# A change to a kernel

A Trainium2 kernel in raw Bass. Each change is traced through the code before it is run; then its result is given, and at the end why.

## The inputs

From the reference program:

~~~python
kernel_name = 'mk_xattn_ffn_d1_seqx_r4_1de65c'
~~~

The reference program's inputs, by name, type and shape:

~~~text
x: float32 [32, 128, 1024]
ctx_4096: float32 [32, 128, 1024]
L0_xattn_Wq: float32 [512, 128]
L0_xattn_Wk: float32 [512, 128]
L0_xattn_Wv: float32 [512, 128]
L0_xattn_Wo: float32 [128, 512]
L0_xattn_bo: float32 [128]
L0_xattn_g: float32 [1, 128, 1]
L0_ffn_weight_q4: int32 [16384, 32]
L0_ffn_weight_scale: float32 [16384, 1]
L0_ffn_bias: float32 [1024]
~~~

## The kernel

This version passes the check below. Parts that the changes do not touch are left out, as marked.

~~~python
from contextlib import ExitStack
import math
import concourse.bass as bass
from concourse import mybir
F32 = mybir.dt.float32
F32R = mybir.dt.float32r
I32 = mybir.dt.int32
ALU = mybir.AluOpType
ACT = mybir.ActivationFunctionType
AX_X = mybir.AxisListType.X
B, C, N = 32, 128, 1024
HEADS, DH = 8, 64
HID = HEADS * DH
P = 128
NC = N // P
JC = HID // P
HALF = N // 2
OUT, GROUP = 1024, 64
NG = N // GROUP
LN_EPS = 1e-5
NORM_MIN = 1e-12
SLOTS = NC
# ... lines 23 to 33 stand in the diff
W_ITERATIONS = (0, 1)
def t_delay(what, n):
    return {"qT": 0 if n < 6 else -1, "ss": -1, "kT": 1, "cT": 1, "xT": -2, "wT": 0}[what]
def t_jobs(t):
    jobs = []
    for i, slot in enumerate(T_ORDER):
        here = list(slot)
        if t in W_ITERATIONS:
            here.append(("wT", i))
        jobs += [(w, n) for w, n in here
                 if t is None or w == "wT" or 0 <= t + t_delay(w, n) < B]
    return jobs
def build(nc, x, ctx_in, wq, wk, wv, wo, bo, g, w_q4, w_scale, f_bias, out):
    x_d = x.rearrange("b c n -> (b c) n")
    c_d = ctx_in.rearrange("b c n -> (b c) n")
    out_d = out.rearrange("b c n -> (b c) n")
    q4_d = w_q4.rearrange("(a p g) j -> a p (g j)", p=P, g=NG)
    scale_d = w_scale.rearrange("(a p g) o -> p a (g o)", p=P, g=NG)
    with ExitStack() as stack:
# ... lines 53 to 71 left out
        cx = sb("cx", [P, N])
        c_hi, c_lo = sb("c_hi", [P, N], F32R), sb("c_lo", [P, N], F32R)
        cT = sb("cT", [P, NC, P])
        ek = sb("ek", [P, N])
        kT = sb("kT", [P, NC, HID])
# ... lines 77 to 80 left out
        m_s = scratch[:, 0:HID]
        a_n = scratch[:, HID:2 * HID].rearrange("p (j o) -> p j o", j=JC)
        r0 = scratch
        a_hi, a_lo = sb("a_hi", [P, JC, P], F32R), sb("a_lo", [P, JC, P], F32R)
# ... lines 85 to 87 left out
        nrm = sb("nrm", [P, N])
        xr = sb("xr", [P, N])
        x1b = sb("x1b", [P, N])
        xT_hi, xT_lo = sb("xT_hi", [P, NC, P], F32R), sb("xT_lo", [P, NC, P], F32R)
        q_max, q_rz = sb("q_max", [P, 2, HEADS]), sb("q_rz", [P, 4, HEADS])
        k_nmax, k_sum = sb("k_nmax", [P, JC]), sb("k_sum", [P, JC])
        k_sum8, k_rz = sb("k_sum8", [P, JC]), sb("k_rz", [P, JC])
        st1, mv1, ve1, rs1 = sb("st1", [P, 12]), sb("mv1", [P, 2]), sb("ve1", [P, 1]), sb("rs1", [P, 1])
        st2, mv2, ve2, rs2 = sb("st2", [P, 12]), sb("mv2", [P, 2]), sb("ve2", [P, 1]), sb("rs2", [P, 1])
        raw = kT
# ... lines 98 to 107 left out
        ob = psum("ob", [P, 512])
        x_loaded, ctx_loaded, res_loaded, stored = sem("x_loaded"), sem("ctx_loaded"), sem("res_loaded"), sem("stored")
# ... lines 110 to 113 left out
        q_logits, k_logits, m_ready, a_ready = sem("q_logits"), sem("k_logits"), sem("m_ready"), sem("a_ready")
        out_ready, y_ready = sem("out_ready"), sem("y_ready")
        turned = {w: sem(f"{w}_turned") for w in PER}
        taken = {w: sem(f"{w}_taken") for w in PER}
        q_exp, k_exp, qT_hi_done, xn_hi_done, c_hi_done = sem("q_exp"), sem("k_exp"), sem("qT_hi_done"), sem("xn_hi_done"), sem("c_hi_done")
        m_copied, a_hi_done, sq_done, sq_hi_done, o1_done = sem("m_copied"), sem("a_hi_done"), sem("sq_done"), sem("sq_hi_done"), sem("o1_done")
        norm_done, ln_done, r0_done, xT_hi_done = sem("norm_done"), sem("ln_done"), sem("r0_done"), sem("xT_hi_done")
        q_max_done, q_sub, q_sum_done, q_rz_done, k_max_done = sem("q_max_done"), sem("q_sub"), sem("q_sum_done"), sem("q_rz_done"), sem("k_max_done")
        k_sum8_done, k_rz_done, a_scaled, st1_done, mv1_done = sem("k_sum8_done"), sem("k_rz_done"), sem("a_scaled"), sem("st1_done"), sem("mv1_done")
        xn_done, clamped, r_done, o_scaled = sem("xn_done"), sem("clamped"), sem("r_done"), sem("o_scaled")
        st2_done, mv2_done, xn1_done, result = sem("st2_done"), sem("mv2_done"), sem("xn1_done"), sem("result")
        st_seen = sem("st_seen")
        q_scaled, xn_lo_done, c_lo_done, a_lo_done, sq_lo_done = sem("q_scaled"), sem("xn_lo_done"), sem("c_lo_done"), sem("a_lo_done"), sem("sq_lo_done")
        ve1_done, rs1_done, ve2_done, rs2_done, newton, x1_done, x1b_done = (
            sem("ve1_done"), sem("rs1_done"), sem("ve2_done"), sem("rs2_done"), sem("newton"), sem("x1_done"), sem("x1b_done"))
        def wait(eng, semaphore, per, t, delay, n):
            if isinstance(t, int) and t + delay >= B:
                return
            until(eng, semaphore, t * per + (delay * per + n))
# ... lines 133 to 135 left out
        def live(t, delay):
            return not isinstance(t, int) or 0 <= t + delay < B
# ... lines 138 to 150 left out
        def _(sp):
# ... lines 152 to 162 left out
            def iteration(t):
# ... lines 164 to 170 left out
                if live(t, -1):
                    until(sp, x1b_done, x1_used)
                    until(sp, xn1_done, x1_used)
                    sp.dma_start(xr[:], x_d[bass.ds(row[-1], P), :]).then_inc(res_loaded, 16)
                if live(t, 2):
                    until(sp, turned["cT"], c_turned)
                    sp.dma_start(cx[:], c_d[bass.ds(row[2], P), :]).then_inc(ctx_loaded, 16)
# ... lines 178 to 188 left out
        def _(pe):
            pe.wait_ge(ident_set, 1)
            pe.wait_ge(raw_loaded, 64)
            for which, bank in ((0, ql[0]), (1, ql[1]), (3, ob)):
# ... lines 193 to 196 left out
            for h in range(HEADS):
                r = slice(DH * (h % 2), DH * (h % 2) + DH)
                j = slice((h // 2) * P, (h // 2 + 1) * P)
                at = HALF * (h % 2) + P * (h // 2)
                mm = pe.matmul(kl[:, at:at + P], raw[r, 2, j], raw[r, 4, j], start=True, stop=True)
# ... lines 202 to 204 left out
            def iteration(t):
# ... lines 206 to 213 left out
                def bank_for(what, n):
                    at = line.index((0, what, n))
                    if at >= 2:
                        back, w, m = line[at - 2]
                        if w == "wT":
                            pe.wait_ge(taken[w], SLOTS * (t + back) + m + 1)
                        else:
                            wait(pe, taken[w], PER[w], t, back + t_delay(w, m), m + 1)
                    return tb[at % 2]
                def turn_q(i, delay):
                    wait(pe, q_scaled, 8, t, delay, i + 1)
                    bank = bank_for("qT", i)
                    for j in range(JC):
                        mm = pe.transpose(bank[:, j * P:(j + 1) * P], qs[:, i % 4, j * P:(j + 1) * P], ident[:])
                    mm.then_inc(turned["qT"], 1)
                def turn_k(j):
                    wait(pe, k_exp, 4, t, 1, j + 1)
                    for half in range(2):
                        bank = bank_for("kT", 2 * j + half)
                        for c in range(4):
# ... lines 234 to 241 stand in the diff
                            mm = pe.transpose(bank[:, c * P:(c + 1) * P], src[:, n * P:(n + 1) * P], ident[:])
                        mm.then_inc(turned[what], 1)
                def k_logit(j):
                    if j == 0:
                        wait(pe, c_lo_done, 1, t, 1, 1)
                        wait(pe, a_scaled, 2, t, 0, 2)
                    wait(pe, k_exp, 4, t, 1, j)
                    w = slice(j * P, (j + 1) * P)
                    for half in range(2):
                        m = slice(half * HALF, (half + 1) * HALF)
                        mm = three_passes(pe, kl[:, m], wkT_hi[:, w], wkT_lo[:, w], c_hi[:, m], c_lo[:, m], True, True)
                    mm.then_inc(k_logits, 1)
                def ffn(p):
                    half = p // 4
                    if p == 0:
                        wait(pe, taken["xT"], 2, t, -2, 2)
                        wait(pe, result, 2, t, -3, 2)
                        if isinstance(t, int) and t == 2:
                            pe.wait_ge(taken["wT"], 16)
                    if p == 4:
                        wait(pe, result, 2, t, -2, 1)
                    o = slice(half * HALF, (half + 1) * HALF)
                    for c in (2 * (p % 4), 2 * (p % 4) + 1):
                        mm = three_passes(pe, yb[:], xT_hi[:, c, :], xT_lo[:, c, :],
                                          wT_hi[:, c, o], wT_lo[:, c, o], c == 0, c == NC - 1)
                    if p % 4 == 3:
                        mm.then_inc(y_ready, 1)
                def m_part(p):
                    if p == 0:
                        wait(pe, taken["kT"], 8, t, 0, 8)
                        wait(pe, taken["cT"], 2, t, 0, 2)
                        wait(pe, o1_done, 2, t, -1, 1)
                    for c in (2 * p, 2 * p + 1):
                        mm = pe.matmul(ob[:], cT[:, c, :], kT[:, c, :], start=(c == 0), stop=(c == NC - 1))
                    if p == 3:
                        mm.then_inc(m_ready, 1)
                def a_part():
                    wait(pe, m_copied, 1, t, 0, 1)
                    wait(pe, k_exp, 4, t, 0, 4)
                    for j in range(JC):
                        mm = pe.matmul(kl[:, j * 2 * P:(j + 1) * 2 * P], m_s[:, j * P:(j + 1) * P],
                                       pT[:, j * 2 * P:(j + 1) * 2 * P], start=True, stop=True)
                    mm.then_inc(a_ready, 1)
                def out_half(half, delay):
                    if half == 0:
                        wait(pe, taken["qT"], 8, t, delay, 4)
                        wait(pe, a_lo_done, 1, t, delay, 1)
                        wait(pe, o1_done, 2, t, -1, 2)
                    else:
                        wait(pe, taken["qT"], 8, t, delay, 8)
                        wait(pe, m_copied, 1, t, 0, 1)
                    for j in range(JC):
                        mm = three_passes(pe, ob[:], a_hi[:, j, :], a_lo[:, j, :],
                                          qT_hi[:, half, j, :], qT_lo[:, half, j, :], j == 0, j == JC - 1)
                    mm.then_inc(out_ready, 1)
                def squares(half):
                    wait(pe, sq_lo_done, 2, t, -1, half + 1)
                    bank = bank_for("ss", half)
                    pe.matmul(bank[:], ones_r[:], sq_hi[:], start=True, stop=False)
                    pe.matmul(bank[:], ones_r[:], sq_lo[:], start=False, stop=True).then_inc(turned["ss"], 1)
                def q_logit(i, delay):
                    if i % 4 == 0:
                        wait(pe, xn_lo_done, 2, t, delay, 1 + i // 4)
                    wait(pe, q_sub, 8, t, delay, i - 1)
                    r = slice(i * P, (i + 1) * P)
                    three_passes(pe, ql[i % 2][:], xn_hi[:, r], xn_lo[:, r], wqT_hi[:], wqT_lo[:],
                                 True, True).then_inc(q_logits, 1)
                q, q_old, keys, tail, feed = live(t, 0), live(t, -1), live(t, 1), live(t, -1), live(t, -2)
# ... lines 310 to 317 stand in the diff
                        turn_q(i - 2, 0)
                    if i < 7 and q:
                        q_logit(i + 1, 0)
# ... lines 321 to 344 stand in the diff
                        if feed:
                            ffn(3)
                        if keys:
# ... lines 348 to 367 stand in the diff
                        for c in range(4):
                            mm = pe.transpose(bank[:, c * P:(c + 1) * P], w_f[:, c * P:(c + 1) * P], ident[:])
                        mm.then_inc(turned["wT"], 1)
            pipeline(pe, iteration, -1)
        def bank_of(t, what, n):
            if isinstance(t, int):
                at = sum(len(t_jobs(s)) for s in range(-1, t)) + t_jobs(t).index((what, n))
            else:
                at = sum(len(t_jobs(s)) for s in range(-1, 3)) + t_jobs(None).index((what, n))
            return tb[at % 2]
        @block.scalar
        def _(act):
            nc.scalar.preload_act_table_set("natural_log_exp_and_others")
            act.wait_ge(raw_turned, 1)
            nc.scalar.copy(wqT_hi[:], ql[0][:]).then_inc(whi_set, 1)
            act.wait_ge(raw_turned, 2)
            nc.scalar.copy(wkT_hi[:], ql[1][:]).then_inc(whi_set, 1)
            act.wait_ge(raw_turned, 3)
            nc.scalar.copy(raw[:, 4, :], ob[:]).then_inc(woT_copied, 1)
            act.wait_ge(p_ready, 1)
            nc.scalar.copy(pT[:].rearrange("p (j a o) -> p a j o", j=JC, a=2),
                           kl[:].rearrange("p (a j o) -> p a j o", j=JC, a=2)).then_inc(p_copied, 1)
            act.wait_ge(smalls_set, 3)
            def iteration(t):
                q, q_old, keys, tail, feed = live(t, 0), live(t, -1), live(t, 1), live(t, -1), live(t, -2)
                def split_q(i, delay):
                    wait(act, turned["qT"], 8, t, delay, i + 1)
                    if i % 4 == 0:
                        wait(act, out_ready, 2, t, delay - 1, i // 4 + 1)
                    nc.scalar.copy(qT_hi[:, i // 4, :, (i % 4) * P:(i % 4 + 1) * P],
                                   bank_of(t, "qT", i)[:].rearrange("p (j n) -> p j n", j=JC)).then_inc(qT_hi_done, 1)
                def q_exponent(i):
                    wait(act, q_sub, 8, t, 0, i + 1)
                    nc.scalar.activation(qs[:, i % 4, :], qs[:, i % 4, :], ACT.Exp).then_inc(q_exp, 1)
                def k_exponent(j):
                    wait(act, k_max_done, 4, t, 1, j + 1)
                    wait(act, turned["kT"], 8, t, 1, 2 * j)
                    if j == 0:
                        wait(act, k_sum8_done, 1, t, 0, 1)
                    nc.scalar.activation(ek[:], kl[:], ACT.Exp, bias=k_nmax[:, j:j + 1],
                                         accum_out=k_sum[:, j:j + 1]).then_inc(k_exp, 1)
                def copy_k(j):
                    for half in range(2):
                        wait(act, turned["kT"], 8, t, 1, 2 * j + half + 1)
                        if j == 0 and half == 0:
                            wait(act, m_ready, 1, t, 0, 1)
# ... lines 414 to 427 stand in the diff
                    wait(act, turned["ss"], 2, t, -1, half + 1)
                    if half == 0:
                        wait(act, turned["xT"], 2, t, -2, 2)
                    nc.scalar.copy(nrm[:, half * HALF:(half + 1) * HALF],
                                   bank_of(t, "ss", half)[:]).then_inc(taken["ss"], 1)
                def split_xn(half, delay):
                    h = slice(half * HALF, (half + 1) * HALF)
# ... lines 435 to 492 stand in the diff
                            if half == 0:
                                wait(act, y_ready, 2, t, -3, 2)
# ... lines 495 to 500 stand in the diff
                        a, wh = u // 2, u % 2
                        nc.scalar.copy(wT_hi[:, 4 * wh:4 * wh + 4, a * P:(a + 1) * P],
                                       bank_of(t, "wT", i)[:].rearrange("p (c k) -> p c k", c=4)).then_inc(wT_hi_done, 1)
                    if isinstance(t, int) and 0 <= SLOTS * t + i + 1 < 2 * OUT // P:
                        u = SLOTS * t + i + 1
                        until(act, w_bits, 2 * u)
                        act.dma_start(q4_i, q4_d[u // 2, :, 256 * (u % 2):256 * (u % 2) + 256]).then_inc(q4_loaded, 16)
            pipeline(act, iteration, -1)
        @block.vector
        def _(dve):
            nc.vector.memset(ones_f, 1.0).then_inc(ones_set, 1)
            nc.vector.memset(pow_half[:], -0.5).then_inc(ones_set, 1)
            nc.vector.memset(eps_c[:], LN_EPS).then_inc(ones_set, 1)
            dve.wait_ge(ones_set, 3)
            nc.vector.tensor_copy(ones_r[:], ones_f).then_inc(smalls_set, 1)
            dve.wait_ge(small_loaded, 64)
            nc.vector.tensor_scalar(g_neg[:], g_c[:], -math.sqrt(C), None, ALU.mult).then_inc(s_gneg, 1)
            nc.vector.tensor_scalar(w_s2, w_s, 2.0 / 15.0, None, ALU.mult).then_inc(smalls_set, 1)
            dve.wait_ge(s_gneg, 1)
            nc.vector.tensor_tensor(bg_neg[:], bo_c[:], g_neg[:], ALU.mult).then_inc(smalls_set, 1)
            dve.wait_ge(whi_set, 1)
            nc.vector.tensor_tensor(wqT_lo[:], ql[0][:], wqT_hi[:], ALU.subtract).then_inc(raw_copied, 1)
            dve.wait_ge(whi_set, 2)
            nc.vector.tensor_tensor(wkT_lo[:], ql[1][:], wkT_hi[:], ALU.subtract).then_inc(raw_copied, 1)
# ... lines 525 to 527 left out
            def iteration(t):
                q, q_old, keys, tail, feed = live(t, 0), live(t, -1), live(t, 1), live(t, -1), live(t, -2)
# ... lines 530 to 532 left out
                def q_subtract(i):
                    wait(dve, q_max_done, 8, t, 0, i + 1)
                    wait(dve, turned["qT"], 8, t, 0, i - 3)
                    nc.vector.tensor_tensor(heads(qs[:, i % 4, :]), heads(ql[i % 2][:]),
                                            q_max[:, i % 2, :].unsqueeze(2).to_broadcast([P, HEADS, DH]),
                                            ALU.subtract).then_inc(q_sub, 1)
                def q_total(i, delay):
                    wait(dve, q_exp, 8, t, delay, i + 1)
                    nc.vector.tensor_reduce(q_rz[:, i % 4, :], heads(qs[:, i % 4, :]), AX_X, ALU.add).then_inc(q_sum_done, 1)
                def q_reciprocal(i, delay):
                    wait(dve, q_sum_done, 8, t, delay, i + 1)
                    nc.vector.reciprocal(q_rz[:, i % 4, :], q_rz[:, i % 4, :]).then_inc(q_rz_done, 1)
                def lo_q(i, delay):
                    at = (slice(None), i // 4, slice(None), slice((i % 4) * P, (i % 4 + 1) * P))
                    wait(dve, qT_hi_done, 8, t, delay, i + 1)
                    nc.vector.tensor_tensor(qT_lo[at], bank_of(t, "qT", i)[:].rearrange("p (j n) -> p j n", j=JC),
                                            qT_hi[at], ALU.subtract).then_inc(taken["qT"], 1)
                def k_maximum(j):
                    wait(dve, k_logits, 4, t, 1, j + 1)
                    nc.vector.tensor_reduce(k_nmax[:, j:j + 1], kl[:], AX_X, ALU.max, negate=True).then_inc(k_max_done, 1)
                def normalise_x(half, delay):
                    h = slice(half * HALF, (half + 1) * HALF)
                    wait(dve, rs1_done, 1, t, delay, 1)
                    nc.vector.tensor_scalar(xa[:, h], xa[:, h], mv1[:, 0:1], rs1[:], ALU.subtract, ALU.mult
                                            ).then_inc(xn_done, 1)
                def finish(half):
                    h = slice(half * HALF, (half + 1) * HALF)
                    wait(dve, y_ready, 2, t, -2, half + 1)
                    if half == 0:
                        wait(dve, x1b_done, 1, t, -2, 1)
                    nc.vector.tensor_tensor(x1b[:, h], yb[:], x1b[:, h], ALU.add).then_inc(result, 1)
                for i in range(SLOTS):
                    if isinstance(t, int) and t in W_ITERATIONS:
                        u = SLOTS * t + i
                        a, wh = u // 2, u % 2
                        pairs = w_i.rearrange("p (n two) -> p n two", two=2)
                        dve.wait_ge(q4_loaded, 16 * (u + 1))
                        wait(dve, turned["wT"], 1, u, 0, 0)
                        nc.vector.tensor_scalar(pairs[:, :, 0], q4_i, 15, None, ALU.bitwise_and).then_inc(w_bits, 1)
                        nc.vector.tensor_scalar(pairs[:, :, 1], q4_i, 4, 15, ALU.logical_shift_right,
                                                ALU.bitwise_and).then_inc(w_bits, 1)
                    if i == 0 and q_old:
                        q_total(7, -1)
                    if i > 0 and q:
# ... lines 577 to 605 stand in the diff
                        for head in range(2):
                            r = slice(DH * head, DH * (head + 1))
# ... lines 608 to 638 stand in the diff
                            nc.vector.bn_stats(st2[:, 6 * half:6 * half + 6], xr[:, half * HALF:(half + 1) * HALF]).then_inc(st2_done, 1)
# ... lines 640 to 657 stand in the diff
                        nc.vector.tensor_tensor(wT_lo[at], bank_of(t, "wT", i)[:].rearrange("p (c k) -> p c k", c=4),
                                                wT_hi[at], ALU.subtract).then_inc(taken["wT"], 1)
            pipeline(dve, iteration, -1)
        @block.gpsimd
        def _(pool):
            pool.wait_ge(ones_set, 3)
            nc.gpsimd.affine_select(out=ident[:], in_=ones_f, compare_op=ALU.is_equal, fill=0.0, base=0,
                                    pattern=[[-1, P]], channel_multiplier=1).then_inc(ident_set, 1)
            pool.wait_ge(small_loaded, 64)
            def iteration(t):
                q, q_old, keys, tail, feed = live(t, 0), live(t, -1), live(t, 1), live(t, -1), live(t, -2)
                def scale_q(i, delay):
                    wait(pool, q_rz_done, 8, t, delay, i + 1)
                    v = qs[:, i % 4, :].rearrange("p (h d) -> p h d", h=HEADS)
                    nc.gpsimd.tensor_tensor(v, v, q_rz[:, i % 4, :].unsqueeze(2).to_broadcast([P, HEADS, DH]),
                                            ALU.mult).then_inc(q_scaled, 1)
                def lo_xn(half, delay):
# ... lines 675 to 682 stand in the diff
                    nc.gpsimd.tensor_tensor(ve[:], mv[:, 1:2], eps_c[:], ALU.add).then_inc(ve_done, 1)
# ... lines 684 to 703 stand in the diff
                        nc.gpsimd.tensor_tensor(x1b[:], xr[:], bias_bc[:], ALU.add).then_inc(x1b_done, 1)
                    if i == 2 and keys:
                        deviation(1, mv1_done, mv1, ve1_done, ve1, rs1_done, rs1)
# ... lines 707 to 721 stand in the diff
                        pool.wait_ge(w_scaled, u + 1)
                        v = w_f.rearrange("p (g e) -> p g e", e=GROUP)
                        nc.gpsimd.tensor_tensor(v, v, w_s[:, a, 8 * wh:8 * wh + 8].unsqueeze(2).to_broadcast([P, 8, GROUP]),
                                                ALU.subtract).then_inc(w_ready, 1)
            pipeline(pool, iteration, -1)
_INS = ["x", "ctx_4096", "L0_xattn_Wq", "L0_xattn_Wk", "L0_xattn_Wv", "L0_xattn_Wo", "L0_xattn_bo", "L0_xattn_g",
        "L0_ffn_weight_q4", "L0_ffn_weight_scale", "L0_ffn_bias"]
def kernel(**inputs):
    import numpy as _np
    import concourse.bacc as _bacc
    from concourse import mybir as _mybir
    from concourse.bass_utils import run_bass_kernel_spmd as _run
    nc = _bacc.Bacc("TRN2", target_bir_lowering=False, num_devices=1)
    arrays, args = {}, []
    for name in _INS:
# ... lines 737 to 743 left out
~~~

## The check

Each version is built for the chip and then run in the instruction-level simulator with its race detector on. The run must end, and the outputs must be finite and agree with the reference within bounds. A version can fail by a data race, a semaphore race, a deadlock, NaN or inf, wrong values, a read of memory that it has not written, or a refusal by the build. The simulator fills memory that was never written with NaN and refuses most reads of bytes that still belong to an earlier tile.

## Change 1, to the kernel above

~~~diff
--- before.py
+++ after.py
@@ -23,11 +23,11 @@
 T_ORDER = [
     [("qT", 6), ("xT", 0), ("xT", 1)],
     [("ss", 0), ("qT", 7)],
-    [("qT", 0)],
+    [("qT", 0), ("ss", 1)],
     [("qT", 1)],
-    [("ss", 1), ("qT", 2), ("kT", 0), ("kT", 1)],
-    [("qT", 3), ("cT", 0), ("cT", 1), ("kT", 2), ("kT", 3)],
-    [("qT", 4), ("kT", 4), ("kT", 5)],
+    [("qT", 2), ("kT", 0), ("kT", 1)],
+    [("qT", 3), ("cT", 0), ("kT", 2), ("kT", 3)],
+    [("qT", 4), ("cT", 1), ("kT", 4), ("kT", 5)],
     [("qT", 5), ("kT", 6), ("kT", 7)],
 ]
 PER = {"qT": 8, "ss": 2, "kT": 8, "cT": 2, "xT": 2, "wT": 8}
@@ -234,8 +234,8 @@
                             n = 4 * half + c
                             mm = pe.transpose(bank[:, c * P:(c + 1) * P], ek[:, n * P:(n + 1) * P], ident[:])
                         mm.then_inc(turned["kT"], 1)
-                def turn_rows(what, src):
-                    for half in range(2):
+                def turn_rows(what, src, halves):
+                    for half in halves:
                         bank = bank_for(what, half)
                         for c in range(4):
                             n = 4 * half + c
@@ -310,8 +310,6 @@
                 for i in range(SLOTS):
                     if i == 1 and tail:
                         squares(0)
-                    if i == 4 and tail:
-                        squares(1)
                     if i < 2 and q_old:
                         turn_q(i + 6, -1)
                     if i >= 2 and q:
@@ -321,24 +319,26 @@
                     if i == 7 and keys:
                         q_logit(0, 1)
                     if i == 0:
+                        if feed:
+                            wait(pe, xn1_done, 1, t, -2, 1)
+                            turn_rows("xT", nrm, (0, 1))
                         if q:
                             m_part(0)
                             m_part(1)
-                        if feed:
-                            wait(pe, xn1_done, 1, t, -2, 1)
-                            turn_rows("xT", nrm)
                     if i == 1:
                         if q:
                             m_part(2)
                             m_part(3)
                         if feed:
                             ffn(0)
-                            ffn(1)
-                    if i == 2:
                         if q_old:
                             out_half(1, -1)
+                    if i == 2:
                         if feed:
+                            ffn(1)
                             ffn(2)
+                        if tail:
+                            squares(1)
                         if q:
                             a_part()
                     if i == 3:
@@ -348,20 +348,20 @@
                             k_logit(0)
                         if feed:
                             ffn(4)
-                    if i == 5 and keys:
-                        wait(pe, ctx_loaded, 16, t, 1, 16)
-                        turn_rows("cT", cx)
                     if 4 <= i <= 6:
+                        if i > 4 and keys:
+                            wait(pe, ctx_loaded, 16, t, 1, 16)
+                            turn_rows("cT", cx, (i - 5,))
                         if feed:
                             ffn(i + 1)
                         if keys:
                             turn_k(i - 4)
                             k_logit(i - 3)
                     if i == 7:
+                        if q:
+                            out_half(0, 0)
                         if keys:
                             turn_k(3)
-                        if q:
-                            out_half(0, 0)
                     if isinstance(t, int) and t in W_ITERATIONS:
                         pe.wait_ge(w_ready, SLOTS * t + i + 1)
                         bank = bank_for("wT", i)
@@ -414,14 +414,14 @@
                         nc.scalar.copy(kT[:, 4 * half:4 * half + 4, j * P:(j + 1) * P],
                                        bank_of(t, "kT", 2 * j + half)[:].rearrange("p (c k) -> p c k", c=4)
                                        ).then_inc(taken["kT"], 1)
-                def leave_out(half):
-                    wait(act, out_ready, 2, t, -1, half + 1)
-                    wait(act, sq_lo_done, 2, t, -1, half)
+                def leave_out(half, delay):
+                    wait(act, out_ready, 2, t, delay, half + 1)
+                    wait(act, sq_lo_done, 2, t, delay, half)
                     nc.scalar.activation(sq[:], ob[:], ACT.Square, bias=bo_c[:]).then_inc(sq_done, 1)
-                    wait(act, turned["ss"], 2, t, -1, half)
+                    wait(act, turned["ss"], 2, t, delay, half)
                     nc.scalar.activation(sq_hi[:], ob[:], ACT.Square, bias=bo_c[:]).then_inc(sq_hi_done, 1)
                     if half == 0:
-                        wait(act, x1_done, 1, t, -2, 1)
+                        wait(act, x1_done, 1, t, delay - 1, 1)
                     nc.scalar.activation(o1[:, half * HALF:(half + 1) * HALF], ob[:], ACT.Identity,
                                          bias=bg_neg[:], scale=g_neg[:]).then_inc(o1_done, 1)
                 def copy_squares(half):
@@ -435,58 +435,22 @@
                     wait(act, xn_done, 2, t, delay, half + 1)
                     wait(act, q_logits, 8, t, delay - 1, 4 * half + 4)
                     nc.scalar.copy(xn_hi[:, h], xa[:, h]).then_inc(xn_hi_done, 1)
+                def copy_c(half):
+                    wait(act, turned["cT"], 2, t, 1, half + 1)
+                    nc.scalar.copy(cT[:, 4 * half:4 * half + 4, :],
+                                   bank_of(t, "cT", half)[:].rearrange("p (c k) -> p c k", c=4)
+                                   ).then_inc(taken["cT"], 1)
                 for i in range(SLOTS):
-                    if i in (0, 3) and tail:
-                        leave_out(0 if i == 0 else 1)
                     if i >= 4 and keys:
                         k_exponent(i - 4)
                     if i == 1 and tail:
                         copy_squares(0)
-                    if i == 4 and tail:
+                    if i == 3 and tail:
                         copy_squares(1)
                     if i < 2 and q_old:
                         split_q(i + 6, -1)
                     if i >= 2 and q:
                         split_q(i - 2, 0)
-                    if q:
-                        q_exponent(i)
-                    if i == 2 and q:
-                        wait(act, m_ready, 1, t, 0, 1)
-                        wait(act, o_scaled, 1, t, -2, 1)
-                        nc.scalar.copy(m_s[:], ob[:]).then_inc(m_copied, 1)
-                    if i == 3 and q:
-                        wait(act, a_scaled, 2, t, 0, 2)
-                        wait(act, out_ready, 2, t, -1, 2)
-                        nc.scalar.copy(a_hi[:], a_n[:]).then_inc(a_hi_done, 1)
-                    if i == 5 and keys:
-                        for half in range(2):
-                            wait(act, turned["cT"], 2, t, 1, half + 1)
-                            if half == 0:
-                                wait(act, m_ready, 1, t, 0, 1)
-                            nc.scalar.copy(cT[:, 4 * half:4 * half + 4, :],
-                                           bank_of(t, "cT", half)[:].rearrange("p (c k) -> p c k", c=4)
-                                           ).then_inc(taken["cT"], 1)
-                    if i >= 4 and keys:
-                        copy_k(i - 4)
-                    if i == 4 and tail:
-                        wait(act, taken["ss"], 2, t, -1, 2)
-                        nc.scalar.activation(nrm[:], nrm[:], ACT.Sqrt).then_inc(norm_done, 1)
-                        nc.scalar.preload_act_table_set("natural_log_exp_and_others")
-                    if i == 5 and tail:
-                        wait(act, clamped, 1, t, -1, 1)
-                        wait(act, a_ready, 1, t, 0, 1)
-                        wait(act, a_lo_done, 1, t, 0, 1)
-                        nc.scalar.activation(r0[:], nrm[:], ACT.Ln).then_inc(ln_done, 1)
-                        wait(act, ln_done, 1, t, -1, 1)
-                        nc.scalar.activation(r0[:], r0[:], ACT.Exp, scale=-1.0).then_inc(r0_done, 1)
-                    if i == 0 and q:
-                        split_xn(1, 0)
-                    if i == 5 and keys:
-                        split_xn(0, 1)
-                    if i == 1 and keys:
-                        wait(act, ctx_loaded, 16, t, 1, 16)
-                        wait(act, k_logits, 4, t, 0, 4)
-                        nc.scalar.copy(c_hi[:], cx[:]).then_inc(c_hi_done, 1)
                     if i == 0 and feed:
                         for half in range(2):
                             wait(act, turned["xT"], 2, t, -2, half + 1)
@@ -495,6 +459,43 @@
                             nc.scalar.copy(xT_hi[:, 4 * half:4 * half + 4, :],
                                            bank_of(t, "xT", half)[:].rearrange("p (c k) -> p c k", c=4)
                                            ).then_inc(xT_hi_done, 1)
+                    if q:
+                        q_exponent(i)
+                    if i == 0 and q:
+                        split_xn(1, 0)
+                    if i == 1 and keys:
+                        wait(act, ctx_loaded, 16, t, 1, 16)
+                        wait(act, k_logits, 4, t, 0, 4)
+                        nc.scalar.copy(c_hi[:], cx[:]).then_inc(c_hi_done, 1)
+                    if i == 1 and q:
+                        wait(act, m_ready, 1, t, 0, 1)
+                        wait(act, o_scaled, 1, t, -2, 1)
+                        nc.scalar.copy(m_s[:], ob[:]).then_inc(m_copied, 1)
+                    if i == 2 and tail:
+                        leave_out(1, -1)
+                    if i == 3 and tail:
+                        wait(act, taken["ss"], 2, t, -1, 2)
+                        nc.scalar.activation(nrm[:], nrm[:], ACT.Sqrt).then_inc(norm_done, 1)
+                        nc.scalar.preload_act_table_set("natural_log_exp_and_others")
+                    if i == 3 and q:
+                        wait(act, a_scaled, 2, t, 0, 2)
+                        wait(act, out_ready, 2, t, -1, 2)
+                        nc.scalar.copy(a_hi[:], a_n[:]).then_inc(a_hi_done, 1)
+                    if 5 <= i <= 6 and keys:
+                        copy_c(i - 5)
+                    if i == 7 and q:
+                        leave_out(0, 0)
+                    if i >= 4 and keys:
+                        copy_k(i - 4)
+                    if i == 4 and tail:
+                        wait(act, clamped, 1, t, -1, 1)
+                        wait(act, a_ready, 1, t, 0, 1)
+                        wait(act, a_lo_done, 1, t, 0, 1)
+                        nc.scalar.activation(r0[:], nrm[:], ACT.Ln).then_inc(ln_done, 1)
+                        wait(act, ln_done, 1, t, -1, 1)
+                        nc.scalar.activation(r0[:], r0[:], ACT.Exp, scale=-1.0).then_inc(r0_done, 1)
+                    if i == 5 and keys:
+                        split_xn(0, 1)
                     if isinstance(t, int) and t in W_ITERATIONS:
                         u = SLOTS * t + i
                         act.wait_ge(turned["wT"], u + 1)
@@ -577,29 +578,44 @@
                         q_total(i - 1, 0)
                     if q:
                         q_maximum(i)
+                    if i == 0 and q_old:
+                        q_reciprocal(7, -1)
+                    if i > 0 and q:
+                        q_reciprocal(i - 1, 0)
+                    if q:
+                        q_subtract(i)
                     if isinstance(t, int) and t in W_ITERATIONS:
                         dve.wait_ge(w_bits, 2 * (u + 1))
                         nc.vector.tensor_tensor(
                             w_f.rearrange("p (g e) -> p g e", e=GROUP), w_i.rearrange("p (g e) -> p g e", e=GROUP),
                             w_s2[:, a, 8 * wh:8 * wh + 8].unsqueeze(2).to_broadcast([P, 8, GROUP]),
                             ALU.mult).then_inc(w_scaled, 1)
-                    if i == 0 and q:
-                        wait(dve, k_exp, 4, t, 0, 4)
-                        nc.vector.tensor_scalar(k_sum8[:], k_sum[:], math.sqrt(DH), None, ALU.mult).then_inc(k_sum8_done, 1)
-                    if i == 0 and q_old:
-                        q_reciprocal(7, -1)
-                    if i > 0 and q:
-                        q_reciprocal(i - 1, 0)
-                    if q:
-                        q_subtract(i)
-                    if i == 0 and q:
-                        wait(dve, k_sum8_done, 1, t, 0, 1)
-                        nc.vector.reciprocal(k_rz[:], k_sum8[:]).then_inc(k_rz_done, 1)
-                        normalise_x(1, 0)
                     if i == 2 and keys:
                         wait(dve, x_loaded, 16, t, 1, 16)
                         for half in range(2):
                             nc.vector.bn_stats(st1[:, 6 * half:6 * half + 6], xa[:, half * HALF:(half + 1) * HALF]).then_inc(st1_done, 1)
+                    if i < 2 and q_old:
+                        lo_q(i + 6, -1)
+                    if i >= 2 and q:
+                        lo_q(i - 2, 0)
+                    if i == 0 and feed:
+                        for half in range(2):
+                            at = slice(4 * half, 4 * half + 4)
+                            wait(dve, xT_hi_done, 2, t, -2, half + 1)
+                            nc.vector.tensor_tensor(xT_lo[:, at, :], bank_of(t, "xT", half)[:].rearrange("p (c k) -> p c k", c=4),
+                                                    xT_hi[:, at, :], ALU.subtract).then_inc(taken["xT"], 1)
+                    if i == 0 and q:
+                        wait(dve, k_exp, 4, t, 0, 4)
+                        nc.vector.tensor_scalar(k_sum8[:], k_sum[:], math.sqrt(DH), None, ALU.mult).then_inc(k_sum8_done, 1)
+                        normalise_x(1, 0)
+                        wait(dve, k_sum8_done, 1, t, 0, 1)
+                        nc.vector.reciprocal(k_rz[:], k_sum8[:]).then_inc(k_rz_done, 1)
+                    if i == 2 and keys:
+                        wait(dve, st1_done, 2, t, 1, 2)
+                        dve.sem_inc(st_seen, 1)
+                        nc.vector.bn_aggr(mv1[:], st1[:]).then_inc(mv1_done, 1)
+                    if i == 3 and feed:
+                        finish(0)
                     if i == 3 and q:
                         wait(dve, a_ready, 1, t, 0, 1)
                         wait(dve, k_rz_done, 1, t, 0, 1)
@@ -608,31 +624,23 @@
                             nc.vector.tensor_tensor(
                                 a_n[r], kl[r].rearrange("p (j a o) -> p j a o", j=JC, a=2)[:, :, head, :],
                                 k_rz[r, :].unsqueeze(2).to_broadcast([DH, JC, P]), ALU.mult).then_inc(a_scaled, 1)
-                    if i < 2 and q_old:
-                        lo_q(i + 6, -1)
-                    if i >= 2 and q:
-                        lo_q(i - 2, 0)
-                    if i == 2 and keys:
-                        wait(dve, st1_done, 2, t, 1, 2)
-                        dve.sem_inc(st_seen, 1)
-                        nc.vector.bn_aggr(mv1[:], st1[:]).then_inc(mv1_done, 1)
-                    if i == 5 and tail:
+                    if i == 4 and keys:
+                        normalise_x(0, 1)
+                    if i == 4 and tail:
                         wait(dve, norm_done, 1, t, -1, 1)
                         nc.vector.tensor_scalar(nrm[:], nrm[:], NORM_MIN, None, ALU.max).then_inc(clamped, 1)
-                    if i == 3 and feed:
-                        finish(0)
-                    if i == 4 and keys:
-                        normalise_x(0, 1)
                     if i == 6 and tail:
                         wait(dve, newton, 1, t, -1, 1)
                         nc.vector.scalar_tensor_tensor(out=nrm[:], in0=nrm[:], scalar=-2.0, in1=r0[:],
                                                        op0=ALU.add, op1=ALU.mult).then_inc(r_done, 1)
-                    if 3 <= i <= 6 and keys:
-                        k_maximum(i - 3)
                     if i == 6 and tail:
                         wait(dve, r_done, 1, t, -1, 1)
                         wait(dve, o1_done, 2, t, -1, 2)
                         nc.vector.tensor_tensor(o1[:], o1[:], nrm[:], ALU.mult).then_inc(o_scaled, 1)
+                    if 3 <= i <= 6 and keys:
+                        k_maximum(i - 3)
+                    if i == 7 and feed:
+                        finish(1)
                     if i == 7 and tail:
                         wait(dve, x1_done, 1, t, -1, 1)
                         for half in range(2):
@@ -640,18 +648,9 @@
                         wait(dve, st2_done, 2, t, -1, 2)
                         dve.sem_inc(st_seen, 1)
                         nc.vector.bn_aggr(mv2[:], st2[:]).then_inc(mv2_done, 1)
-                    if i == 0 and feed:
-                        wait(dve, rs2_done, 1, t, -2, 1)
+                        wait(dve, rs2_done, 1, t, -1, 1)
                         nc.vector.tensor_scalar(nrm[:], xr[:], mv2[:, 0:1], rs2[:], ALU.subtract, ALU.mult
                                                 ).then_inc(xn1_done, 1)
-                    if i == 7 and feed:
-                        finish(1)
-                    if i == 0 and feed:
-                        for half in range(2):
-                            at = slice(4 * half, 4 * half + 4)
-                            wait(dve, xT_hi_done, 2, t, -2, half + 1)
-                            nc.vector.tensor_tensor(xT_lo[:, at, :], bank_of(t, "xT", half)[:].rearrange("p (c k) -> p c k", c=4),
-                                                    xT_hi[:, at, :], ALU.subtract).then_inc(taken["xT"], 1)
                     if isinstance(t, int) and t in W_ITERATIONS:
                         at = (slice(None), slice(4 * wh, 4 * wh + 4), slice(a * P, (a + 1) * P))
                         dve.wait_ge(wT_hi_done, u + 1)
@@ -675,8 +674,8 @@
                     h = slice(half * HALF, (half + 1) * HALF)
                     wait(pool, xn_hi_done, 2, t, delay, half + 1)
                     nc.gpsimd.tensor_tensor(xn_lo[:, h], xa[:, h], xn_hi[:, h], ALU.subtract).then_inc(xn_lo_done, 1)
-                def lo_squares(half):
-                    wait(pool, sq_hi_done, 2, t, -1, half + 1)
+                def lo_squares(half, delay):
+                    wait(pool, sq_hi_done, 2, t, delay, half + 1)
                     nc.gpsimd.tensor_tensor(sq_lo[:], sq[:], sq_hi[:], ALU.subtract).then_inc(sq_lo_done, 1)
                 def deviation(delay, mv_done, mv, ve_done, ve, rs_done, rs):
                     wait(pool, mv_done, 1, t, delay, 1)
@@ -684,20 +683,18 @@
                     wait(pool, ve_done, 1, t, delay, 1)
                     nc.gpsimd.tensor_tensor(rs[:], ve[:], pow_half[:], ALU.pow).then_inc(rs_done, 1)
                 for i in range(SLOTS):
-                    if i == 0 and feed:
-                        deviation(-2, mv2_done, mv2, ve2_done, ve2, rs2_done, rs2)
                     if i == 0 and q_old:
                         scale_q(7, -1)
                     if i > 0 and q:
                         scale_q(i - 1, 0)
-                    if i in (0, 3) and tail:
-                        lo_squares(0 if i == 0 else 1)
+                    if i == 2 and tail:
+                        lo_squares(1, -1)
                     if i == 0 and q:
                         lo_xn(1, 0)
                     if i == 1 and keys:
                         wait(pool, c_hi_done, 1, t, 1, 1)
                         nc.gpsimd.tensor_tensor(c_lo[:], cx[:], c_hi[:], ALU.subtract).then_inc(c_lo_done, 1)
-                    if i == 1 and feed:
+                    if i == 2 and feed:
                         wait(pool, stored, 16, t, -3, 16)
                         if isinstance(t, int) and t == 2:
                             pool.wait_ge(turned["wT"], 16)
@@ -707,15 +704,19 @@
                     if i == 3 and q:
                         wait(pool, a_hi_done, 1, t, 0, 1)
                         nc.gpsimd.tensor_tensor(a_lo[:], a_n[:], a_hi[:], ALU.subtract).then_inc(a_lo_done, 1)
-                    if i == 5 and tail:
+                    if i == 4 and tail:
                         wait(pool, r0_done, 1, t, -1, 1)
                         nc.gpsimd.tensor_tensor(nrm[:], nrm[:], r0[:], ALU.mult).then_inc(newton, 1)
                     if i == 5 and keys:
                         lo_xn(0, 1)
-                    if i == 7 and tail:
+                    if i == 6 and tail:
                         wait(pool, o_scaled, 1, t, -1, 1)
                         wait(pool, res_loaded, 16, t, -1, 16)
                         nc.gpsimd.tensor_tensor(xr[:], o1[:], xr[:], ALU.add).then_inc(x1_done, 1)
+                    if i == 7 and tail:
+                        deviation(-1, mv2_done, mv2, ve2_done, ve2, rs2_done, rs2)
+                    if i == 7 and q:
+                        lo_squares(0, 0)
                     if isinstance(t, int) and t in W_ITERATIONS:
                         u = SLOTS * t + i
                         a, wh = u // 2, u % 2
~~~

### Trace

1. Hunks in order.
- `T_ORDER`: ss1 moves to slot 2 after qT0, cT0 stays in slot 5, cT1 moves to slot 6 (banks `tb`).
- PE: `turn_rows` takes halves; xT goes before `m_part(0)`; `out_half(1,-1)` moves to i=1, `ffn(1)` and `squares(1)` to i=2; cT is split over i=5 and 6; `out_half(0,0)` goes before `turn_k(3)` (`ob`, `yb`, `tb`).
- ACT: `leave_out(0,0)` at i=7 and `leave_out(1,-1)` at i=2; `m_s` copy at i=1; Sqrt at i=3; Ln/Exp at i=4; `copy_c` loses its `m_ready` wait.
- DVE: `xn1` moves to i=7, delay -1; clamp to i=4; several blocks reordered.
- Pool: mv2 deviation at i=7, `lo_squares` at i=7 and 2, x1b at i=2, newton at i=4, x1 at i=6.

2. Does PE turn in `T_ORDER` order? Slot 0: `turn_q(6,-1)`, xT0, xT1. Slot 1: `squares(0)`, qT7. Slot 2: `turn_q(0)` precedes the i==2 block, then `squares(1)`. Slot 5: qT3, cT0, kT2, kT3. Slot 6: qT4, cT1, kT4, kT5. Slot 7: qT5, kT6, kT7. wT ends each slot. Every row matches. The total stays 8+2+8+2+2 = 22, even, so the parity in the loop holds.

3. Can the bank waits block? ss1 follows qT7, qT0, so it needs taken qT7 (`lo_q(7,-1)`, DVE i=1). With wT present it needs wT1, taken at the end of slot 1. kT3 needs cT0: ACT runs `copy_c(0)` before `copy_k(1)`. kT5 needs cT1, also copied first. cT0 needs kT1 (or wT4). xT1 needs qT6: DVE runs `lo_q(6,-1)` before its xT block and has no need of ACT's later `q_exponent(0)`. All point backward.

4. `ob`. Writes in order: `out_half(0)` of t-1 at i=7, M of t, `out_half(1)` of t-1, `out_half(0)` of t. `m_part(0)` waits o1_done 2(t-1)+1, given by `leave_out(0,0)` of t-1, whose last read of `ob` that is. `out_half(1,-1)` waits m_copied t+1. `out_half(0,0)` waits o1_done 2t. At t=5 these are 9, 6 and 10, each produced by an earlier step.

5. At t=32 the `m_copied` wait is skipped and no `m_part` runs. May `out_half(1,-1)` overwrite `ob` under ACT's o1 read of half 0? It waits taken["qT"] 256; that needs qT_hi_done from `split_q(7,-1)`, on ACT at t=32 i=1, behind `leave_out(0,0)` at t=31 i=7. The Trainium skill's PSUM page gives the ScalarE queue as strict FIFO. `wait(act, turned["qT"]…)` sits behind the earlier ops too, and the same ACT chain protected the earlier placement.

6. `leave_out(0,0)` at t: sq waits sq_lo_done 2t, the pool's read of half 1 of t-1 (i=2). sq_hi waits turned["ss"] 2t, from `squares(1)` at i=2. o1 waits x1_done t, from pool i=6 of this iteration. At t=0 all are 0. `leave_out(1,-1)` waits sq_lo_done 2t-1 and turned ss 2t-1, from pool i=7 before and PE i=1. sq_lo is rewritten only after sq_hi_done, hence after the preceding squares. No overlap.

7. Is there a cycle at i=7? PE: turn_q(5), q_logit(0,1), out_half(0,0), turn_k(3). ACT: k_exponent(3), split_q(5), q_exponent(7), leave_out, copy_k(3). leave_out needs x1_done: pool i=6, needing o_scaled (DVE i=6, needing o1_done 2t from ACT i=2) and res_loaded. turn_k(3) needs kT5 (or wT6) taken, qT5 taken and k_exp, all before copy_k(3). DVE: lo_q(5), finish(1) (ffn(7), PE i=6), st2, mv2, then rs2_done. Pool: scale_q(6), deviation, lo_squares. DVE's wait is met by the pool after mv2, and the pool needs nothing later from DVE. It moves.

8. i=1 and 2. ACT i=1 waits m_ready after q_exponent(1) and c_hi; PE gives m_ready before out_half(1). ACT leave_out(1) then feeds pool lo_squares(1), then PE squares(1), then a_part. Pool scale_q(1) needs q_exp(1), issued before the M copy. ACT i=3 takes ss1, and DVE clamps at i=4. Forward again.

9. i=3: DVE now runs finish(0) before a_scaled. finish(0) needs ffn(3), which PE issues before `k_logit(0)` (that one waits a_scaled), and x1b_done from pool i=2, which needs stored of t-3. The printed lines do not show the store; its place in sp is left out.

10. `scratch`. The `m_s` copy waits o_scaled t-1 (index t-2), which ends r0's reads at i=6 of t-1. Ln at i=4 waits a_ready and a_lo_done of t. Newton, r_done and o_scaled follow by semaphore. Closed.

11. `nrm`. xn1 of t-1 writes at i=7 after rs2_done, which follows mv2, x1_done and o_scaled. PE reads it at t+1 i=0 after xn1_done count t. `copy_squares(0)` at t+1 i=1 waits turned["xT"] 2t, so nothing overwrites it early. At t=1 that count is 0 and no xn1 has run. Index 31 is written at t=32 and turned at t=33.

12. `xr`, `x1b`. xn1 and the later x1b both read xr; sp reloads it only after x1b_done and xn1_done. `x1_used` is set in left-out lines, but the index pairing of both semaphores is unchanged. rs2 and ve2 are rewritten after mv2_done, behind the prior xn1 on DVE. xn1's mv2 read is covered by rs2_done.

13. `copy_c` lost m_ready. At i=5 ACT has already waited m_ready t+1 in the M copy at i=1 whenever q is live; at t=-1 no M read exists. cx is reloaded after turned["cT"], and its c_hi and c_lo reads precede k_logit(0), which precedes the turns. c_turned itself is set in left-out lines.

14. W iterations. The aliases of w_f, w_i and q4_i are left out. x1b still waits turned["wT"] 16 at t==2. `leave_out(0,0)` now touches sq, sq_hi and o1 at t=0, but they were already in use at t=1, itself a W iteration. w_scaled moves only behind q_subtract, keeping its w_bits and turned["wT"] waits. Slot 7's w_ready sits behind pool lo_squares, fed by out_half(0,0), which PE issues before its wT wait.

15. Weighing: no cycle, missing wait or bank mismatch was found. The riskiest new access is `leave_out(0,0)` writing o1 while the previous residual add may still read it; `wait(act, x1_done, 1, t, delay - 1, 1)` closes it. What remains open is the left-out sp waits and aliases. The forecast is a pass.

Verdict before the run: it passes the check (chance of passing: 88 in 100).

### Result

The version passed the check.

## Why change 1 passed

A near version deadlocked:

~~~text
DeadlockException: Deadlock detected!
simulate(): machine quiescent with 29 timeline(s) still parked — deadlock:
  core 0 I-2253: parked on SemWait { wait: SyncWait { sync_type: semaphore, id: 127, ant_name: Some("qT_turned"), wait_mode: sem_ge_imm, wait_value: Some(10), wait_reg: None }, receive_overhead_ns: 8 }
  core 0 I-3164: parked on SemWait { wait: SyncWait { sync_type: semaphore, id: 141, ant_name: Some("qT_hi_done"), wait_mode: sem_ge_imm, wait_value: Some(10), wait_reg: None }, receive_overhead_ns: 7 }
[cut]
~~~

From that version to this one:

~~~diff
--- before.py
+++ after.py
@@ -446,4 +446,6 @@
                     if i == 1 and tail:
                         copy_squares(0)
+                    if i == 3 and tail:
+                        copy_squares(1)
                     if i < 2 and q_old:
                         split_q(i + 6, -1)
@@ -473,5 +475,4 @@
                         leave_out(1, -1)
                     if i == 3 and tail:
-                        copy_squares(1)
                         wait(act, taken["ss"], 2, t, -1, 2)
                         nc.scalar.activation(nrm[:], nrm[:], ACT.Sqrt).then_inc(norm_done, 1)
~~~

The tight place is the order of `copy_squares(1)` and `split_q(1, 0)` on the ScalarE queue at i=3. In iteration 1, `W_ITERATIONS` appends one wT job per slot. The turn order there runs qT0, ss1, wT2, qT1, so `bank_for("qT", 1)` finds ss1 two back and waits for `taken["ss"]` to reach 2. `turn_q(1, 0)` therefore cannot raise `turned["qT"]` to 8·1+2 = 10 until `copy_squares(1)` has completed.

The passing version puts `copy_squares(1)` before `split_q(i - 2, 0)`. The copy needs only ss1 turned, which PE issues at i=2. The near version had it inside the later Sqrt block, behind the split. ScalarE then waited for qT_turned 10 while PE waited for the copy queued behind that wait.

The message prints the wait for qT_turned 10 and one for qT_hi_done 10, which matches `lo_q(1, 0)` on VectorE. PE's wait on `taken["ss"]` is not among the lines shown; it follows from the code. The rule comes from the code: a bank's reader must not be queued behind a wait for a transpose that needs that bank.

In an iteration without wT jobs, qT1 has qT0 two back and qT2 has ss1. The late copy would still precede `split_q(2, 0)` at i=4, so the circle needs iteration 1. Iteration 0 has no tail.

On a chip. No chip run of this version is shown, and a pass in the simulator leaves that open.

The trace in hindsight. The forecast was right, but the deciding edge was never tested. Step 3 ended "All point backward" after checking ss1, kT3, kT5, cT0 and xT1, not qT1, which waits on ss1 at t=1. Step 8 said "ACT i=3 takes ss1" without placing that copy before `split_q(1, 0)`. Step 4's 9, 6 and 10, step 5's 256 and step 2's 22 all hold. Steps 9, 12, 13 and 14 rested partly on left-out sp lines or aliases. The pass settles those doubts for the simulator only. Step 15 named the o1 write as riskiest; its wait is real, but the near failure lay in the queue order of the ss1 copy.

To carry over. When transposes sharing alternating banks are reordered, list the job two back for every job, separately for iterations that add jobs. Check that the instruction releasing that bank is not queued behind a wait for the job that needs it.
